# A change to a kernel

A Trainium2 kernel in raw Bass. Each change is traced through the code before it is run; then its result is given, and at the end why.

## The inputs

From the reference program:

~~~python
kernel_name = 'mk_vit_tower_d1_tok_img256_94b556'
~~~

The reference program's inputs, by name, type and shape:

~~~text
x: float32 [8, 3, 512, 512]
L0_tok_Wp: float32 [768, 256]
L0_tok_bp: float32 [256]
L0_tok_W1: float32 [2, 256]
L0_tok_b1: float32 [256]
L0_tok_W2: float32 [256, 256]
L0_tok_b2: float32 [256]
L0_attn_ln_gamma: float32 [256]
L0_attn_ln_beta: float32 [256]
L0_attn_W_qkv: float32 [768, 256]
L0_attn_W_gate: float32 [256, 256]
L0_attn_b_gate: float32 [256]
L0_attn_W_final: float32 [256, 256]
L0_attn_b_final: float32 [256]
L0_ffn_W1: float32 [256, 1024]
L0_ffn_b1: float32 [1024]
L0_ffn_Wg: float32 [1024, 8]
L0_ffn_bg: float32 [8]
L0_ffn_Wd: float32 [8, 1024, 256]
L0_ffn_bd: float32 [8, 256]
~~~

## The kernel

This version passes the check below. Parts that the changes do not touch are left out, as marked.

~~~python
from contextlib import ExitStack
import concourse.bass as bass
from concourse import mybir
F32 = mybir.dt.float32
F32R = mybir.dt.float32r
I32 = mybir.dt.int32
ALU = mybir.AluOpType
ACT = mybir.ActivationFunctionType
AX_X = mybir.AxisListType.X
P = 128
IMAGES = 8
TOKENS = 1024
TILES = TOKENS // P
ALL_TILES = IMAGES * TILES
D = 256
DC = D // P
KC = 3 * 16 * 16 // P
HALF = TOKENS // 2
HEADS, HD = 8, 32
GROUPS = HEADS // 4
STEPS = HEADS * TILES
HID = 1024
HC = HID // P
EXPERTS = 8
SLOTS = ALL_TILES + EXPERTS
GROUP = 4
SORT_GROUPS = SLOTS // GROUP
G_STEPS = STEPS // GROUPS
PR = 8
SR = 2
O_BANK, SPARE = 4, 6
EPS = 1e-5
SCALE = float(HD) ** -0.5
def vit_layer_kernel(nc, x, w_patch, pos_in, pos_w1, pos_w2, pos_bias, ln_gamma, ln_beta, w_qk, w_v,
                     w_gate, b_gate, w_final, b_final, w_ffn1, b_ffn1, w_router, b_router, w_down,
                     b_down, identity, upper, rank, slot_start, token_id, out):
    xn_rows = nc.dram_tensor("xn_rows", (ALL_TILES * P, D), F32).ap()
    h_rows = nc.dram_tensor("h_rows", (ALL_TILES * P, D), F32).ap()
    y_rows = nc.dram_tensor("y_rows", (SLOTS * P, D), F32).ap()
    sorted_ids = nc.dram_tensor("sorted_ids", (SLOTS * P, 1), I32).ap()
# ... lines 41 to 44 left out
    with ExitStack() as ctx:
        def sem(name):
            return ctx.enter_context(nc.semaphore(name))
        def tensor(stack, name, shape, dt=F32):
            return stack.enter_context(nc.sbuf_tensor(name, shape, dt))
        ps = ctx.enter_context(nc.psum_tensor("ps", [P, 8, 512], F32))
# ... lines 51 to 59 left out
        wg = tensor(sa, "wg", [P, DC, D])
# ... lines 61 to 73 left out
        at = tensor(sa, "at", [P, DC, TOKENS])
# ... lines 75 to 78 left out
        vs = tensor(sa, "vs", [P, 2, 4, HD])
        pr = tensor(sa, "pr", [P, PR, TOKENS])
# ... lines 81 to 89 left out
        gate = tensor(sa, "gate", [P, DC, TOKENS])
# ... lines 91 to 129 left out
        S = {}
# ... lines 131 to 140 left out
        def both(name):
            return S[name + "0"], S[name + "1"]
# ... lines 143 to 148 left out
        N_CONSTS = 18
        def wait(eng, name, value):
            if not isinstance(value, int) or value > 0:
                eng.wait_ge(S[name] if isinstance(name, str) else name, value)
        def hold(eng, name, value):
            if not isinstance(value, int):
                value = eng.to_reg(value)
                eng.wait_ge(S["setup"], 1)
            wait(eng, name, value)
        def over_images(eng, body):
            body(0, 0, False, True)
            with eng.Fori(0, (IMAGES - 2) // 2) as j:
                body(j * 2 + 1, 1, True, True)
                body(j * 2 + 2, 0, True, True)
            body(IMAGES - 1, (IMAGES - 1) % 2, True, False)
        def over_groups(eng, body):
            body(0, 0)
            body(1, 1)
            with eng.Fori(1, SORT_GROUPS // 2) as j:
                body(j * 2, 0)
                body(j * 2 + 1, 1)
        def over_pairs(eng, count, body):
            body(0)
            with eng.Fori(1, count) as j:
                body(j)
        QK1_AT = {m: divmod(m, 2) for m in range(8)}
        EMBED_AT = {8 + m: divmod(m, 3) for m in range(24)}
        GATE_AT = {G_STEPS + 2 + m: divmod(m, 2) for m in range(4)}
        TURN_AT = {G_STEPS + 6 + j: j for j in range(8)}
        QK0_AT = {G_STEPS + 15 + 3 * j + c: (j, c) for j in range(4) for c in range(2)}
        LOW1_AT = {k + 2: j for k, (j, c) in QK1_AT.items() if c == 1}
        LOW0_AT = {k + 2: j for k, (j, c) in QK0_AT.items() if c == 1}
        NORM_AT = {2 + t: t for t in range(TILES)}
        INVERT_AT = {G_STEPS + 12 + 2 * q: q for q in range(8)}
        SCALE_AT = {4 * i + 5: i for i in range(15) if i != 7}
        WEIGH_AT = {4 * i + 6 + j: (i, j) for i in range(15) if i != 7 for j in range(2)}
        assert max(EMBED_AT) < G_STEPS and max(LOW0_AT) < STEPS
        block = ctx.enter_context(nc.Block())
        @block.sync
        def _(sp):
            for dst, src in ((posin, pos_in), (posw1, pos_w1), (posw2, pos_w2), (posbias, pos_bias),
                             (wp[:], w_patch), (ident[:], identity), (vecs[:, 0, :], ln_gamma),
                             (vecs[:, 1, :], ln_beta), (vecs[:, 2, :], b_gate), (wqk[:], w_qk), (wv[:], w_v),
                             (wg[:], w_gate), (wfin[:], w_final), (bfin[:], b_final), (wf1[:], w_ffn1),
                             (bf1[:], b_ffn1), (wr[:], w_router), (pick[:], rank[:, 0, EXPERTS:])):
                sp.dma_start(dst, src).then_inc(S["consts"], 16)
            sp.dma_start(sorted_ids.rearrange("(p q) o -> p (q o)", p=P), token_id[:, ALL_TILES:]
                         ).then_inc(S["ids_zero"], 16)
            def load_tile(b, t):
                sp.dma_start(xt[:, t % 2], x[b, t]).then_inc(x_in[t % 2], 16)
            def load_rest(b):
                for t in range(2, TILES):
                    hold(sp, "emb_mm", b * TILES + t - 1)
                    load_tile(b, t)
            def load_stack(b, g):
                hold(sp, "qk_lo", b * 8 + 4 * (g + 1))
                hold(sp, "score_mm", b * STEPS + g * G_STEPS)
                for hh in range(4):
                    for r in range(3):
                        src = slice(32 * hh, 32 * hh + 32)
                        dst = slice(32 * r, 32 * r + 32)
                        sp.dma_start(stq[dst, hh, :].bitcast(F32), qk[src, 0, r % 2, :].bitcast(F32)
                                     ).then_inc(stacked[g], 16)
                        sp.dma_start(stk[dst, hh, :].bitcast(F32), qk[src, 1, r // 2, :].bitcast(F32)
                                     ).then_inc(stacked[g], 16)
            load_tile(0, 0)
            load_tile(0, 1)
            load_rest(0)
            def image(b, par, before, after):
                load_stack(b, 0)
                if after:
                    for t in range(2):
                        hold(sp, "emb_mm", b * TILES + 7 + t)
                        load_tile(b + 1, t)
                    load_rest(b + 1)
                load_stack(b, 1)
            over_images(sp, image)
            sp.wait_ge(S["lg_done"], 2 * IMAGES)
            sp.wait_ge(S["h_out"], 16 * IMAGES)
            sp.wait_ge(S["xn_out"], 16 * IMAGES)
            for dst, src in ((up[:], upper), (rnk[:], rank[:, :, 0:EXPERTS]), (brt[:], b_router),
                             (sst[:], slot_start), (tid[:], token_id[:, 0:ALL_TILES]), (bd[:], b_down)):
# ... lines 231 to 236 left out
            def rows_out(g, i):
                hold(sp, "y_ready", g * 2 + 2)
                sp.dma_start(y_view[g], yo[:, i]).then_inc(y_out[i], 16)
            over_groups(sp, rows_out)
            def tokens_out(j):
                for i in range(2):
                    hold(sp, "o_ready", j * 2 + i - 1)
                    sp.dma_start(hr[:, i], h_view[j * 2 + i]).then_inc(hr_in[i], 16)
                for i in range(2):
                    hold(sp, "o_ready", j * 2 + i + 1)
                    sp.dma_start(out_view[j * 2 + i], yg[:, i]).then_inc(o_out[i], 16)
            over_pairs(sp, IMAGES // 2, tokens_out)
            for i in range(2):
                sp.wait_ge(o_out[i], 16 * (IMAGES // 2))
                sp.wait_ge(y_out[i], 16 * (SORT_GROUPS // 2))
        @block.gpsimd
        def _(pool):
            nc.gpsimd.memset(half_neg[:], -0.5).then_inc(S["pow_ready"], 1)
            pool.wait_ge(S["pow_ready"], 1)
            def root(ln, b):
                hold(pool, f"var{ln}", b + 1)
                nc.gpsimd.tensor_scalar(vare[:, ln - 1], mv[:, ln - 1, :, 1], EPS, None, ALU.add
                                        ).then_inc(S[f"eps{ln}"], 1)
                wait(pool, f"eps{ln}", b + 1)
                nc.gpsimd.tensor_tensor(rstd[:, ln - 1], vare[:, ln - 1], half_neg[:], ALU.pow
                                        ).then_inc(S[f"rstd{ln}"], 1)
            def front(b, par):
                root(1, b)
                root(2, b)
                h = hres[:, par]
                hold(pool, "n_ready", b + 1)
                nc.gpsimd.tensor_tensor(h, h, a[:], ALU.add).then_inc(S["h_sum"], 1)
                wait(pool, "h_sum", b + 1)
                nc.gpsimd.tensor_tensor(h, h, bfin[:, None, :].broadcast_to([P, TILES, D]), ALU.add
                                        ).then_inc(S["ha_ready"], 1)
            def add_one(b, c):
                for hf in range(2):
                    piece = gate[:, c, hf * HALF:(hf + 1) * HALF]
                    hold(pool, "g_exp", b * 4 + 2 * c + hf + 1)
                    nc.gpsimd.tensor_scalar(piece, piece, 1.0, None, ALU.add).then_inc(S["g_one"], 1)
            def store_rear(b, par):
                hold(pool, "fin_h", b * 4 + 4)
                nc.gpsimd.dma_start(h_view[b], hres[:, par]).then_inc(S["h_out"], 16)
                hold(pool, "xn_ready", b + 1)
                nc.gpsimd.dma_start(xn_view[b], n[:]).then_inc(S["xn_out"], 16)
            front(0, 0)
            def image(b, par, before, after):
                if before:
                    root(3, b - 1)
                add_one(b, 0)
                if before:
                    store_rear(b - 1, 1 - par)
                if after:
                    front(b + 1, 1 - par)
                add_one(b, 1)
            over_images(pool, image)
            root(3, IMAGES - 1)
            store_rear(IMAGES - 1, (IMAGES - 1) % 2)
            pool.wait_ge(S["ids_zero"], 16)
            def place_ids(j):
                for i in range(2):
                    hold(pool, "inv_stage", j * 2 + i + 1)
                    for k in range(8):
                        nc.gpsimd.indirect_dma_start(
                            sorted_ids, bass.IndirectOffsetOnAxis(inv_pos[:, i, k:k + 1], 0),
                            inv_tok[:, i, k:k + 1], None).then_inc(inv_out[i], 16)
            over_pairs(pool, ALL_TILES // 16, place_ids)
            pool.wait_ge(S["inv_in"], 16)
            def gather_rows(g, i):
                hold(pool, "gt_mm", g * 2 - 2)
                nc.gpsimd.tensor_copy(idx[:, i], inv[:, bass.ds(g * GROUP, GROUP)]).then_inc(S["idx_ready"], 1)
                hold(pool, "idx_ready", g + 1)
                for t in range(GROUP):
                    nc.gpsimd.indirect_dma_start(
                        xg[:, i, t, :], None, xn_rows,
                        bass.IndirectOffsetOnAxis(idx[:, i, t:t + 1], 0)).then_inc(xg_in[i], 16)
            over_groups(pool, gather_rows)
            for i in range(2):
                pool.wait_ge(y_out[i], 16 * (SORT_GROUPS // 2))
            def gather_tokens(j):
                for i in range(2):
                    hold(pool, o_out[i], j * 16)
                    nc.gpsimd.tensor_copy(back[:, i], place_i[:, bass.ds(j * 16 + 8 * i, 8)]
                                          ).then_inc(S["back_idx"], 1)
                    hold(pool, "back_idx", j * 2 + i + 1)
                    for k in range(8):
                        nc.gpsimd.indirect_dma_start(
                            yg[:, i, k, :], None, y_rows,
                            bass.IndirectOffsetOnAxis(back[:, i, k:k + 1], 0)).then_inc(yg_in[i], 16)
            over_pairs(pool, IMAGES // 2, gather_tokens)
        @block.tensor
        def _(pe):
            mm = nc.tensor.matmul
            def spare(j):
                return ps[:, SPARE + j % 2, :]
            pe.wait_ge(S["consts"], 16 * N_CONSTS)
            for c in range(DC):
                for hf in range(2):
                    mm(ps[:, 2 * c + hf, :], posw1[:, c * P:(c + 1) * P], posin[:, hf * HALF:(hf + 1) * HALF],
                       start=True, stop=True).then_inc(S["pos_mm"], 1)
            pe.wait_ge(S["pos_relu"], 4)
            pe.wait_ge(S["setup"], 1)
            for t in range(TILES):
                o = ps[:, 4 + t // 2, (t % 2) * D:(t % 2 + 1) * D]
                for c in range(DC):
                    mm(o, posr[:, c, t * P:(t + 1) * P], posw2[:, c, :], start=(c == 0), stop=False, skip_group_check=True)
                mm(o, ones[0:2, :], posbias, start=False, stop=True, skip_group_check=True).then_inc(S["pos_mm2"], 1)
            pe.wait_ge(S["pos_done"], 4)
            def embed(b, t, part):
                if part == 0:
                    wait(pe, x_in[t % 2], b * 64 + 16 * (t // 2 + 1))
                    if t >= 2:
                        wait(pe, "emb_h", b * TILES + t - 1)
                for k in range(2 * part, 2 * part + 2):
                    last = mm(spare(t)[:, 0:D], xt[:, t % 2, k, :], wp[:, k, :], start=(k == 0), stop=(k == KC - 1))
                if part == 2:
                    last.then_inc(S["emb_mm"], 1)
            def turn(b, j):
                hf, w = j // 4, j % 4
                wait(pe, "n_ready", b + 1)
                if j >= 2:
                    wait(pe, "tr_read", b * 8 + j - 1)
                src, c = (n, a)[w // 2], w % 2
                for t in range(4):
                    last = nc.tensor.transpose(spare(j)[:, t * P:(t + 1) * P],
                                               src[:, 4 * hf + t, c * P:(c + 1) * P], ident[:])
                last.then_inc(S["tr_mm"], 1)
            def project(b, g, j, c):
                hf, w = j // 2, j % 2
                if j >= 2 and c == 0:
                    wait(pe, "qk_lo", b * 8 + 4 * g + j - 1)
                last = mm(spare(j), wqk[:, c, w * D + g * P:w * D + (g + 1) * P],
                          nt[:, c, hf * HALF:(hf + 1) * HALF], start=(c == 0), stop=(c == DC - 1))
                if c == DC - 1:
                    last.then_inc(S["qk_mm"], 1)
            def score(b, k):
                g, i, hh = k // G_STEPS, (k % G_STEPS) // 4, k % 4
                if k % G_STEPS == 0:
                    wait(pe, stacked[g], (b * 24 + 24) * 16)
                if k >= SR:
                    wait(pe, "exp_done", b * STEPS + k - SR + 1)
                for j in range(2):
                    last = mm(ps[:, 2 * (k % SR) + j, :], stq[:, hh, i * P:(i + 1) * P],
                              stk[:, hh, j * 512:(j + 1) * 512], start=True, stop=True)
                last.then_inc(S["score_mm"], 1)
            def weigh(b, gi, j):
                i = gi % TILES
                if j == 0:
                    wait(pe, "vs_ready", b * 16 + gi + 1)
                    if i == 0:
                        wait(pe, "og_ready", b * 4 + 2 * (gi // TILES))
                for hh in range(4):
                    last = mm(ps[32 * hh:32 * hh + 32, O_BANK + j, :], vs[:, gi % 2, hh, :],
                              pr[:, (4 * gi + hh) % PR, j * 512:(j + 1) * 512],
                              start=(i == 0), stop=(i == TILES - 1))
                if j == 1:
                    last.then_inc(S["pv_mm"], 1)
            def values(b, pair):
                if pair == 0:
                    wait(pe, "qk_lo", b * 8 + 4)
                for j in (2 * pair, 2 * pair + 1):
                    if j >= 2:
                        wait(pe, "v_read", b * 4 + j - 1)
                    for t in range(2):
                        for c in range(DC):
                            last = mm(spare(j)[:, t * D:(t + 1) * D], nt[:, c, (2 * j + t) * P:(2 * j + t + 1) * P],
                                      wv[:, c, :], start=(c == 0), stop=(c == DC - 1), skip_group_check=True)
                    last.then_inc(S["v_mm"], 1)
            def gates(b, c2, hf, c):
                last = mm(spare(hf), wg[:, c, c2 * P:(c2 + 1) * P],
                          at[:, c, hf * HALF:(hf + 1) * HALF], start=(c == 0), stop=(c == DC - 1))
                if c == DC - 1:
                    last.then_inc(S["g_mm"], 1)
            def final(b):
                wait(pe, "og_ready", b * 4 + 4)
                for j in range(4):
                    if j >= 2:
                        wait(pe, "fin_h", b * 4 + j - 1)
                    elif isinstance(b, int) and b == IMAGES - 1:
                        wait(pe, "g_exp", b * 4 + 3 + j)
                    else:
                        wait(pe, "v_read", b * 4 + 7 + j)
                    for t in range(2):
                        for c in range(DC):
                            last = mm(spare(j)[:, t * D:(t + 1) * D], gate[:, c, (2 * j + t) * P:(2 * j + t + 1) * P],
                                      wfin[:, c, :], start=(c == 0), stop=(c == DC - 1), skip_group_check=True)
                    last.then_inc(S["fin_mm"], 1)
            def norm_turn(b):
                wait(pe, "xn_ready", b + 1)
                for j in range(4):
                    hf, c = j // 2, j % 2
                    if j >= 2:
                        wait(pe, "xt_read", b * 4 + j - 1)
                    for t in range(4):
                        last = nc.tensor.transpose(spare(j)[:, t * P:(t + 1) * P],
                                                   n[:, 4 * hf + t, c * P:(c + 1) * P], ident[:])
                    last.then_inc(S["xt_mm"], 1)
            def hidden(b, hf, k, bank):
                for c in range(DC):
                    last = mm(spare(bank), wf1[:, c, k * P:(k + 1) * P], nt[:, c, hf * HALF:(hf + 1) * HALF],
                              start=(c == 0), stop=(c == DC - 1))
                last.then_inc(S["ff_mm"], 1)
            def partial_logits(b, hf, bank):
                wait(pe, "ff_act", b * 16 + 8 * hf + 8)
                for k in range(HC):
                    cg = 32 * (k % 4)
                    last = mm(spare(bank)[cg:cg + 32, :], wr[:, k, :], ht[:, k, :], start=(k < 4), stop=(k >= 4))
                last.then_inc(S["lg_mm"], 1)
            def turn_logits(b, hf, bank):
                wait(pe, "lt_ready", b * 2 + hf + 1)
                for t in range(4):
                    last = mm(spare(bank)[:, t * EXPERTS:(t + 1) * EXPERTS], lt[:, t * P:(t + 1) * P], pick[:],
                              start=True, stop=True)
                last.then_inc(S["lg2_mm"], 1)
            def router(b):
                for k in range(HC):
                    if k == 0:
                        wait(pe, "xt_read", b * 4 + 4)
                    if k >= 2:
                        wait(pe, "ff_act", b * 16 + k - 1)
                    hidden(b, 0, k, k)
                partial_logits(b, 0, 0)
                hidden(b, 1, 0, 1)
                turn_logits(b, 0, 0)
                for k in range(1, HC):
                    if k == 2:
                        wait(pe, "lg_done", b * 2 + 1)
                    else:
                        wait(pe, "ff_act", b * 16 + 8 + (k - 1 if k > 2 else 1))
                    hidden(b, 1, k, 1 if k == 1 else k)
            def front_start(b):
                for t in range(TILES):
                    for part in range(3):
                        embed(b, t, part)
                wait(pe, "emb_h", b * TILES + TILES)
                for j in range(8):
                    turn(b, j)
                wait(pe, "tr_read", b * 8 + 8)
                for j in range(4):
                    for c in range(DC):
                        project(b, 0, j, c)
            front_start(0)
            def image(b, par, before, after):
                values(b, 0)
                if before:
                    weigh(b - 1, 15, 0)
                    weigh(b - 1, 15, 1)
                values(b, 1)
                if before:
                    final(b - 1)
                for hf in range(2):
                    if before:
                        wait(pe, "fin_h", b * 4 - 1 + hf)
                    else:
                        wait(pe, "v_read", b * 4 + 3 + hf)
                    for c in range(DC):
                        gates(b, 0, hf, c)
                for k in range(STEPS):
                    if k == G_STEPS:
                        if after:
                            wait(pe, "emb_h", (b + 1) * TILES + TILES)
                        else:
                            wait(pe, "qk_lo", b * 8 + 8)
                        if before:
                            norm_turn(b - 1)
                        weigh(b, 7, 0)
                        weigh(b, 7, 1)
                        if before:
                            router(b - 1)
                    score(b, k)
                    if before and k == G_STEPS:
                        partial_logits(b - 1, 1, 0)
                    if before and k == G_STEPS + 1:
                        turn_logits(b - 1, 1, 1)
                    if k in QK1_AT:
                        j, c = QK1_AT[k]
                        if j < 2 and c == 0:
                            wait(pe, "g_exp", b * 4 + 1 + j)
                        project(b, 1, j, c)
                    if after and k in EMBED_AT:
                        t, part = EMBED_AT[k]
                        if t < 2 and part == 0:
                            wait(pe, "qk_lo", b * 8 + 7 + t)
                        embed(b + 1, t, part)
                    if k in GATE_AT:
                        hf, c = GATE_AT[k]
                        if before and hf == 0 and c == 0:
                            wait(pe, "lg_done", b * 2)
                        gates(b, 1, hf, c)
                    if after and k in TURN_AT:
                        if TURN_AT[k] < 2:
                            wait(pe, "g_exp", b * 4 + 3 + TURN_AT[k])
                        turn(b + 1, TURN_AT[k])
                    if after and k in QK0_AT:
                        j, c = QK0_AT[k]
                        if j == 0 and c == 0:
                            wait(pe, "tr_read", b * 8 + 16)
                        project(b + 1, 0, j, c)
                    if k in WEIGH_AT:
                        weigh(b, *WEIGH_AT[k])
            over_images(pe, image)
            weigh(IMAGES - 1, 15, 0)
            weigh(IMAGES - 1, 15, 1)
            final(IMAGES - 1)
            pe.wait_ge(S["fin_h"], IMAGES * 4)
            norm_turn(IMAGES - 1)
            router(IMAGES - 1)
            partial_logits(IMAGES - 1, 1, 0)
            turn_logits(IMAGES - 1, 1, 1)
            pe.wait_ge(S["r_oh"], 1)
            pe.wait_ge(S["c_consts"], 16 * 6)
            oh_flat = oh[:].rearrange("p t e -> p (t e)")
            mm(ps[:, 0, :], up[:], oh_flat, start=True, stop=True)
            mm(ps[:, 1, :], ones[:], oh_flat, start=True, stop=True).then_inc(S["r_mm"], 1)
            pe.wait_ge(S["slots_ready"], 1)
            pe.wait_ge(S["wd_in"], 16 * EXPERTS)
            def group_hidden(g, i):
                wait(pe, xg_in[i], g * 32 + 64 if i == 0 else g * 32 + 32)
                for c in range(DC):
                    wait(pe, "gt_read", g * 2 + c - 1)
                    for t in range(GROUP):
                        last = nc.tensor.transpose(ps[:, c, t * P:(t + 1) * P],
                                                   xg[:, i, t, c * P:(c + 1) * P], ident[:])
                    last.then_inc(S["gt_mm"], 1)
                wait(pe, "gt_read", g * 2 + 2)
                for k in range(HC):
                    wait(pe, "gf_act", g * 8 + k - 3)
                    for c in range(DC):
                        last = mm(ps[:, 2 + k % 4, :], wf1[:, c, k * P:(k + 1) * P], xgt[:, i, c, :],
                                  start=(c == 0), stop=(c == DC - 1))
                    last.then_inc(S["gf_mm"], 1)
# ... lines 568 to 590 left out
        def _(act):
            actv = nc.scalar.activation
            def spare(j):
                return ps[:, SPARE + j % 2, :]
            for j in range(4):
                act.wait_ge(S["pos_mm"], j + 1)
                actv(posr[:, j // 2, (j % 2) * HALF:(j % 2 + 1) * HALF], ps[:, j, :], ACT.Relu).then_inc(S["pos_relu"], 1)
            for j in range(4):
                act.wait_ge(S["pos_mm2"], 2 * j + 2)
                actv(posb[:, 2 * j:2 * j + 2, :].rearrange("p t d -> p (t d)"), ps[:, 4 + j, :], ACT.Identity
                     ).then_inc(S["pos_done"], 1)
            def turned(b, j):
                hf, w = j // 4, j % 4
                wait(act, "tr_mm", b * 8 + j + 1)
                if w < 2:
                    actv(nt[:, w, hf * HALF:(hf + 1) * HALF], spare(j), ACT.Identity,
                         bias=beta[:, w:w + 1], scale=gamma[:, w:w + 1]).then_inc(S["tr_read"], 1)
                else:
                    actv(at[:, w - 2, hf * HALF:(hf + 1) * HALF], spare(j), ACT.Identity).then_inc(S["tr_read"], 1)
            def high(b, g, j):
                hf, w = j // 2, j % 2
                wait(act, "qk_mm", b * 8 + 4 * g + j + 1)
                if j == 0:
                    if g == 0:
                        wait(act, stacked[1], b * 24 * 16)
                    else:
                        wait(act, stacked[0], (b * 24 + 24) * 16)
                actv(qk[:, w, 0, hf * HALF:(hf + 1) * HALF], spare(j), ACT.Identity,
                     scale=(SCALE if w == 0 else 1.0)).then_inc(S["qk_hi"], 1)
            def gated_exp(b, c, hf):
                wait(act, "g_mm", b * 4 + 2 * c + hf + 1)
                actv(gate[:, c, hf * HALF:(hf + 1) * HALF], spare(hf), ACT.Exp,
                     bias=nbgate[:, c:c + 1], scale=-1.0).then_inc(S["g_exp"], 1)
            def router(b):
                for j in range(4):
                    wait(act, "xt_mm", b * 4 + j + 1)
                    actv(nt[:, j % 2, (j // 2) * HALF:(j // 2 + 1) * HALF], spare(j), ACT.Identity).then_inc(S["xt_read"], 1)
                for hf in range(2):
                    for k in range(HC):
                        bank = 1 if hf == 1 and k == 0 else k
                        wait(act, "ff_mm", b * 16 + 8 * hf + k + 1)
                        if hf == 1:
                            wait(act, "lg_mm", b * 2 + 1)
                        actv(ht[:, k, :], spare(bank), ACT.Gelu, bias=bf1[:, k:k + 1]).then_inc(S["ff_act"], 1)
            for j in range(8):
                turned(0, j)
            for j in range(4):
                high(0, 0, j)
            def image(b, par, before, after):
                for j in range(4):
                    wait(act, "v_mm", b * 4 + j + 1)
                    wait(act, "vs_ready", b * 16)
                    actv(v[:, 2 * j:2 * j + 2, :].rearrange("p t d -> p (t d)"), spare(j), ACT.Identity
                         ).then_inc(S["v_read"], 1)
                if before:
                    wait(act, "fin_mm", b * 4)
                for hf in range(2):
                    gated_exp(b, 0, hf)
                for k in range(STEPS):
                    if k == G_STEPS and before:
                        router(b - 1)
                    wait(act, "max_done", b * STEPS + k + 1)
                    if k >= PR:
                        wait(act, "pv_mm", b * 16 + (k - PR) // 4 + 1)
                    actv(pr[:, k % PR, :], ps[:, 2 * (k % SR):2 * (k % SR) + 2, :].rearrange("p a n -> p (a n)"),
                         ACT.Exp, bias=nmax[:, k % 16:k % 16 + 1], accum_out=rsum[:, k % 16:k % 16 + 1]
                         ).then_inc(S["exp_done"], 1)
                    if after and k in TURN_AT:
                        turned(b + 1, TURN_AT[k])
                    if k in QK1_AT and QK1_AT[k][1] == 1:
                        high(b, 1, QK1_AT[k][0])
                    if k in GATE_AT and GATE_AT[k][1] == 1:
                        gated_exp(b, 1, GATE_AT[k][0])
                    if after and k in QK0_AT and QK0_AT[k][1] == 1:
                        high(b + 1, 0, QK0_AT[k][0])
            over_images(act, image)
            router(IMAGES - 1)
            act.wait_ge(S["r_exp"], 1)
            actv(ee[:], ee[:], ACT.Exp).then_inc(S["r_exp"], 1)
            def group_hidden(g, i):
                for k in range(HC):
                    wait(act, "gf_mm", g * 8 + k + 1)
                    if k == 0:
                        wait(act, "y_mm", g * 2 - 2)
                    actv(hg[:, i, k, :], ps[:, 2 + k % 4, :], ACT.Gelu, bias=bf1[:, k:k + 1]).then_inc(S["gf_act"], 1)
            over_groups(act, group_hidden)
        @block.vector
        def _(dve):
            V = nc.vector
            def spare(j):
                return ps[:, SPARE + j % 2, :]
            V.memset(ones[:], 1.0).then_inc(S["setup"], 1)
            dve.wait_ge(S["consts"], 16 * N_CONSTS)
            V.tensor_scalar(nbgate[:], bgate, -1.0, None, ALU.mult).then_inc(S["setup"], 1)
            dve.wait_ge(S["setup"], 2)
            def stats(src, b, ln):
                for t in range(TILES):
                    last = V.bn_stats(bst[:, ln - 1, t, :], src[:, t, :])
                last.then_inc(S[f"stats{ln}"], 1)
                hold(dve, f"stats{ln}", b + 1)
                for t in range(TILES):
                    last = V.bn_aggr(mv[:, ln - 1, t, :], bst[:, ln - 1, t, :])
                last.then_inc(S[f"var{ln}"], 1)
            def normalise(dst, src, b, ln, done):
                hold(dve, f"rstd{ln}", b + 1)
                for t in range(TILES):
                    last = V.tensor_scalar(dst[:, t, :], src[:, t, :], mv[:, ln - 1, t, 0:1],
                                           rstd[:, ln - 1, t:t + 1], ALU.subtract, ALU.mult)
                last.then_inc(S[done], 1)
            def embedded(b, par, t):
                wait(dve, "emb_mm", b * TILES + t + 1)
                if t == 0:
                    wait(dve, "h_out", b * 16 - 16)
                V.tensor_tensor(hres[:, par, t, :], spare(t)[:, 0:D], posb[:, t, :], ALU.add).then_inc(S["emb_h"], 1)
            def norm_1(b, par):
                wait(dve, "emb_h", b * TILES + TILES)
                stats(hres[:, par], b, 1)
                normalise(a, hres[:, par], b, 1, "a_ready")
            def stats_2(b):
                wait(dve, "a_ready", b + 1)
                stats(a, b, 2)
            def norm_2(b, before):
                if before:
                    wait(dve, "xn_out", b * 16 - 16)
                    wait(dve, "xt_mm", b * 4 - 4)
                normalise(n, a, b, 2, "n_ready")
            def low(b, g, j):
                hf, w = j // 2, j % 2
                wait(dve, "qk_hi", b * 8 + 4 * g + j + 1)
                V.scalar_tensor_tensor(
                    qk[:, w, 1, hf * HALF:(hf + 1) * HALF], spare(j), SCALE if w == 0 else 1.0,
                    qk[:, w, 0, hf * HALF:(hf + 1) * HALF].bitcast(F32), ALU.mult, ALU.subtract
                ).then_inc(S["qk_lo"], 1)
            def scale_v(b, gi):
                g, i = gi // TILES, gi % TILES
                col = (4 * gi) % 16
                wait(dve, "exp_done", b * STEPS + 4 * gi + 4)
                V.reciprocal(rinv[:, gi % 2, :], rsum[:, col:col + 4]).then_inc(S["rinv_done"], 1)
                wait(dve, "rinv_done", b * 16 + gi + 1)
                wait(dve, "pv_mm", b * 16 + gi - 1)
                V.tensor_tensor(vs[:, gi % 2], v[:, i, g * P:(g + 1) * P].rearrange("p (a d) -> p a d", a=4),
                                rinv[:, gi % 2, :, None].broadcast_to([P, 4, HD]), ALU.mult).then_inc(S["vs_ready"], 1)
            def invert(b, c, q):
                if q % 4 == 0:
                    wait(dve, "g_one", b * 4 + 2 * c + q // 4 + 1)
                piece = gate[:, c, q * P:(q + 1) * P]
                V.reciprocal(piece, piece).then_inc(S["g_ready"], 1)
            def gated(b, g):
                wait(dve, "pv_mm", b * 16 + 8 * (g + 1))
                wait(dve, "g_ready", b * 16 + 8 * (g + 1))
                for j in range(2):
                    piece = gate[:, g, j * 512:(j + 1) * 512]
                    V.tensor_tensor(piece, ps[:, O_BANK + j, :], piece, ALU.mult).then_inc(S["og_ready"], 1)
            def added(b, par):
                h = hres[:, par].rearrange("p t d -> p (t d)")
                wait(dve, "ha_ready", b + 1)
                for j in range(4):
                    wait(dve, "fin_mm", b * 4 + j + 1)
                    V.tensor_tensor(h[:, j * 512:(j + 1) * 512], h[:, j * 512:(j + 1) * 512], spare(j), ALU.add
                                    ).then_inc(S["fin_h"], 1)
            def stats_3(b, par):
                wait(dve, "fin_h", b * 4 + 4)
                stats(hres[:, par], b, 3)
            def norm_3(b, par, t):
                if t == 0:
                    wait(dve, "tr_mm", b * 8 + 16 if not isinstance(b, int) or b < IMAGES - 1 else b * 8 + 8)
                    hold(dve, "rstd3", b + 1)
                last = V.tensor_scalar(n[:, t, :], hres[:, par, t, :], mv[:, 2, t, 0:1], rstd[:, 2, t:t + 1],
                                       ALU.subtract, ALU.mult)
                if t == TILES - 1:
                    last.then_inc(S["xn_ready"], 1)
            def logit_sums(b, hf):
                wait(dve, "lg_mm", b * 2 + hf + 1)
                if hf == 1:
                    wait(dve, "lg2_mm", b * 2 + 1)
                V.tensor_copy(lt[:], spare(0)).then_inc(S["lt_ready"], 1)
            def keep_logits(b, hf):
                wait(dve, "lg2_mm", b * 2 + hf + 1)
                V.tensor_copy(logits[:, bass.ds(b * TILES + 4 * hf, 4), :],
                              spare(hf)[:, 0:4 * EXPERTS].rearrange("p (t e) -> p t e", e=EXPERTS)
                              ).then_inc(S["lg_done"], 1)
            for t in range(TILES):
# ... lines 773 to 778 left out
            def image(b, par, before, after):
                if before:
                    scale_v(b - 1, 15)
                    gated(b - 1, 1)
                    added(b - 1, 1 - par)
                    stats_3(b - 1, 1 - par)
                for k in range(STEPS):
                    if k == G_STEPS:
                        scale_v(b, 7)
                        if after:
                            norm_1(b + 1, 1 - par)
                            stats_2(b + 1)
                            norm_2(b + 1, before)
                        for q in range(8):
                            invert(b, 0, q)
                        gated(b, 0)
                        if before:
                            logit_sums(b - 1, 0)
                            keep_logits(b - 1, 0)
                    wait(dve, "score_mm", b * STEPS + k + 1)
                    V.reduce_max(nmax[:, k % 16:k % 16 + 1],
                                 ps[:, 2 * (k % SR):2 * (k % SR) + 2, :].rearrange("p a n -> p (a n)"),
                                 AX_X, negate=True).then_inc(S["max_done"], 1)
                    if before and k == G_STEPS:
                        logit_sums(b - 1, 1)
                    if before and k == G_STEPS + 1:
                        keep_logits(b - 1, 1)
                    if k in SCALE_AT:
                        scale_v(b, SCALE_AT[k])
                    if before and k in NORM_AT:
                        norm_3(b - 1, 1 - par, NORM_AT[k])
                    if k in INVERT_AT:
                        invert(b, 1, INVERT_AT[k])
                    if k in LOW1_AT:
                        low(b, 1, LOW1_AT[k])
                    if after and k in EMBED_AT and EMBED_AT[k][1] == 2:
                        embedded(b + 1, 1 - par, EMBED_AT[k][0])
                    if after and k in LOW0_AT:
                        low(b + 1, 0, LOW0_AT[k])
            over_images(dve, image)
            last_b, last_par = IMAGES - 1, (IMAGES - 1) % 2
            scale_v(last_b, 15)
            gated(last_b, 1)
            added(last_b, last_par)
            stats_3(last_b, last_par)
# ... lines 824 to 830 left out
            def link(ins):
                links[0] += 1
                ins.then_inc(S["chain"], 1)
                dve.wait_ge(S["chain"], links[0])
            wide = [P, ALL_TILES, EXPERTS]
            dve.wait_ge(S["lg_done"], 2 * IMAGES)
            dve.wait_ge(S["c_consts"], 16 * 6)
            link(V.tensor_tensor(logits[:], logits[:], brt[:], ALU.add))
# ... lines 839 to 866 left out
            def stage_ids(j):
                for i in range(2):
                    wait(dve, inv_out[i], j * 128)
                    V.tensor_copy(inv_tok[:, i], tid[:, bass.ds(j * 16 + 8 * i, 8)])
                    V.tensor_copy(inv_pos[:, i], place_a[:, 2, bass.ds(j * 16 + 8 * i, 8)]).then_inc(S["inv_stage"], 1)
# ... lines 872 to 879 left out
            def turned_rows(g, i):
                for c in range(DC):
                    wait(dve, "gt_mm", g * 2 + c + 1)
                    V.tensor_copy(xgt[:, i, c, :], ps[:, c, :]).then_inc(S["gt_read"], 1)
            def expert_rows(g, i):
                wait(dve, y_out[i], g * 8 if i == 0 else g * 8 - 8)
                for j in range(2):
                    wait(dve, "y_mm", g * 2 + j + 1)
                    V.tensor_copy(yo[:, i, 2 * j:2 * j + 2, :].rearrange("p t d -> p (t d)"), ps[:, 6 + j, :]
                                  ).then_inc(S["y_ready"], 1)
# ... lines 890 to 898 left out
            def finish(j):
                for i in range(2):
                    V.tensor_copy(pcol[:, i], prob[:, bass.ds(j * 16 + 8 * i, 8)]).then_inc(S["pcol_ready"], 1)
                    wait(dve, "pcol_ready", j * 2 + i + 1)
                    wait(dve, yg_in[i], j * 128 + 128)
                    wait(dve, hr_in[i], j * 16 + 16)
                    for k in range(8):
                        last = V.scalar_tensor_tensor(yg[:, i, k, :], yg[:, i, k, :], pcol[:, i, k:k + 1], hr[:, i, k, :],
                                                      ALU.mult, ALU.add)
                    last.then_inc(S["o_ready"], 1)
            over_pairs(dve, IMAGES // 2, finish)
def kernel(**inputs):
# ... lines 911 to 914 left out
    def chunked(w):
        return c(w.reshape(-1, P, w.shape[-1]).transpose(1, 0, 2))
# ... lines 917 to 921 left out
    pos_in = np.stack([np.repeat(grid, 32), np.tile(grid, 32), np.ones(TOKENS, f32)])
    w_qkv = a["L0_attn_W_qkv"].T
    router = np.concatenate([a["L0_ffn_Wg"], np.zeros((HID, 32 - EXPERTS), f32)], 1)
    pick = np.tile(np.concatenate([np.eye(EXPERTS, dtype=f32), np.zeros((32 - EXPERTS, EXPERTS), f32)]), (4, 1))
    rank = np.tile((EXPERTS - np.arange(EXPERTS, dtype=f32)), (P, ALL_TILES, 1))
# ... lines 927 to 929 left out
    arrays = {
# ... lines 931 to 943 left out
        "b_final": c(np.tile(a["L0_attn_b_final"], (P, 1))),
# ... lines 945 to 947 left out
        "b_router": c(np.tile(a["L0_ffn_bg"], (P, ALL_TILES, 1))),
# ... lines 949 to 953 left out
        "slot_start": c(np.tile(np.arange(SLOTS, dtype=f32) * P, (P, 1))),
# ... lines 955 to 957 left out
    aps = [nc.dram_tensor(k, v.shape, mybir.dt.from_np(v.dtype), kind="ExternalInput").ap() for k, v in arrays.items()]
    aps.append(nc.dram_tensor("out", (IMAGES, TOKENS, D), F32, kind="ExternalOutput").ap())
# ... lines 960 to 963 left out
~~~

## The check

Each version is built for the chip and then run in the instruction-level simulator with its race detector on. The run must end, and the outputs must be finite and agree with the reference within bounds. A version can fail by a data race, a semaphore race, a deadlock, NaN or inf, wrong values, a read of memory that it has not written, or a refusal by the build. The simulator fills memory that was never written with NaN and refuses most reads of bytes that still belong to an earlier tile. The race detector takes semaphore waits and drains, with what follows from them, as order. Queue order serves between TensorE's matmuls and transposes, except in the row-tile case below; on another engine it does not order a compute instruction's write after an earlier compute instruction's read, whatever the distance. It also counts as data races, when nothing orders them, two engines on one PSUM bank and 32-partition quadrant, reads included; two matmuls from different row tiles of one tiling mode into one bank and quadrant; and two Pool instructions in which different Q7 cores both read or both write the same 16 partitions, the cores being counted from each operand's start partition. A wait on an engine's compute instruction covers its earlier compute instructions. Most reads of SBUF or PSUM bytes last written under another tensor's name are refused, padding included.

## Change 1, to the kernel above

~~~diff
--- before.py
+++ after.py
@@ -173,15 +173,14 @@
                 body(j)
         QK1_AT = {m: divmod(m, 2) for m in range(8)}
         EMBED_AT = {8 + m: divmod(m, 3) for m in range(24)}
-        GATE_AT = {G_STEPS + 2 + m: divmod(m, 2) for m in range(4)}
-        TURN_AT = {G_STEPS + 6 + j: j for j in range(8)}
-        QK0_AT = {G_STEPS + 15 + 3 * j + c: (j, c) for j in range(4) for c in range(2)}
+        TURN_AT = {G_STEPS + 3 + j: j for j in range(8)}
+        QK0_AT = {G_STEPS + 13 + 3 * j + c: (j, c) for j in range(4) for c in range(2)}
         LOW1_AT = {k + 2: j for k, (j, c) in QK1_AT.items() if c == 1}
         LOW0_AT = {k + 2: j for k, (j, c) in QK0_AT.items() if c == 1}
         NORM_AT = {2 + t: t for t in range(TILES)}
-        INVERT_AT = {G_STEPS + 12 + 2 * q: q for q in range(8)}
-        SCALE_AT = {4 * i + 5: i for i in range(15) if i != 7}
-        WEIGH_AT = {4 * i + 6 + j: (i, j) for i in range(15) if i != 7 for j in range(2)}
+        INVERT_AT = {11 + 2 * q: q for q in range(8)}
+        SCALE_AT = {4 * i + 4: i for i in range(15) if i != 7}
+        WEIGH_AT = {4 * i + 5 + j: (i, j) for i in range(15) if i != 7 for j in range(4)}
         assert max(EMBED_AT) < G_STEPS and max(LOW0_AT) < STEPS
         block = ctx.enter_context(nc.Block())
         @block.sync
@@ -269,10 +268,10 @@
                 wait(pool, "h_sum", b + 1)
                 nc.gpsimd.tensor_tensor(h, h, bfin[:, None, :].broadcast_to([P, TILES, D]), ALU.add
                                         ).then_inc(S["ha_ready"], 1)
-            def add_one(b, c):
-                for hf in range(2):
-                    piece = gate[:, c, hf * HALF:(hf + 1) * HALF]
-                    hold(pool, "g_exp", b * 4 + 2 * c + hf + 1)
+            def add_one(b):
+                for j in range(4):
+                    piece = gate[:, j // 2, (j % 2) * HALF:(j % 2 + 1) * HALF]
+                    hold(pool, "g_exp", b * 4 + j + 1)
                     nc.gpsimd.tensor_scalar(piece, piece, 1.0, None, ALU.add).then_inc(S["g_one"], 1)
             def store_rear(b, par):
                 hold(pool, "fin_h", b * 4 + 4)
@@ -283,12 +282,11 @@
             def image(b, par, before, after):
                 if before:
                     root(3, b - 1)
-                add_one(b, 0)
+                add_one(b)
                 if before:
                     store_rear(b - 1, 1 - par)
                 if after:
                     front(b + 1, 1 - par)
-                add_one(b, 1)
             over_images(pool, image)
             root(3, IMAGES - 1)
             store_rear(IMAGES - 1, (IMAGES - 1) % 2)
@@ -386,10 +384,10 @@
                     if i == 0:
                         wait(pe, "og_ready", b * 4 + 2 * (gi // TILES))
                 for hh in range(4):
-                    last = mm(ps[32 * hh:32 * hh + 32, O_BANK + j, :], vs[:, gi % 2, hh, :],
-                              pr[:, (4 * gi + hh) % PR, j * 512:(j + 1) * 512],
-                              start=(i == 0), stop=(i == TILES - 1))
-                if j == 1:
+                    last = mm(ps[32 * hh:32 * hh + 32, O_BANK + j // 2, (j % 2) * D:(j % 2 + 1) * D], vs[:, gi % 2, hh, :],
+                              pr[:, (4 * gi + hh) % PR, j * D:(j + 1) * D],
+                              start=(i == 0), stop=(i == TILES - 1), skip_group_check=True)
+                if j == 3:
                     last.then_inc(S["pv_mm"], 1)
             def values(b, pair):
                 if pair == 0:
@@ -402,19 +400,17 @@
                             last = mm(spare(j)[:, t * D:(t + 1) * D], nt[:, c, (2 * j + t) * P:(2 * j + t + 1) * P],
                                       wv[:, c, :], start=(c == 0), stop=(c == DC - 1), skip_group_check=True)
                     last.then_inc(S["v_mm"], 1)
-            def gates(b, c2, hf, c):
-                last = mm(spare(hf), wg[:, c, c2 * P:(c2 + 1) * P],
-                          at[:, c, hf * HALF:(hf + 1) * HALF], start=(c == 0), stop=(c == DC - 1))
-                if c == DC - 1:
-                    last.then_inc(S["g_mm"], 1)
+            def gates(b, c2, hf):
+                for c in range(DC):
+                    last = mm(spare(hf), wg[:, c, c2 * P:(c2 + 1) * P],
+                              at[:, c, hf * HALF:(hf + 1) * HALF], start=(c == 0), stop=(c == DC - 1))
+                last.then_inc(S["g_mm"], 1)
             def final(b):
                 wait(pe, "og_ready", b * 4 + 4)
                 for j in range(4):
                     if j >= 2:
                         wait(pe, "fin_h", b * 4 + j - 1)
-                    elif isinstance(b, int) and b == IMAGES - 1:
-                        wait(pe, "g_exp", b * 4 + 3 + j)
-                    else:
+                    elif not isinstance(b, int) or b < IMAGES - 1:
                         wait(pe, "v_read", b * 4 + 7 + j)
                     for t in range(2):
                         for c in range(DC):
@@ -479,18 +475,19 @@
             def image(b, par, before, after):
                 values(b, 0)
                 if before:
-                    weigh(b - 1, 15, 0)
-                    weigh(b - 1, 15, 1)
+                    for j in range(4):
+                        weigh(b - 1, 15, j)
                 values(b, 1)
                 if before:
                     final(b - 1)
-                for hf in range(2):
-                    if before:
-                        wait(pe, "fin_h", b * 4 - 1 + hf)
+                for j in range(4):
+                    if j >= 2:
+                        wait(pe, "g_exp", b * 4 + j - 1)
+                    elif before:
+                        wait(pe, "fin_h", b * 4 - 1 + j)
                     else:
-                        wait(pe, "v_read", b * 4 + 3 + hf)
-                    for c in range(DC):
-                        gates(b, 0, hf, c)
+                        wait(pe, "v_read", b * 4 + 3 + j)
+                    gates(b, j // 2, j % 2)
                 for k in range(STEPS):
                     if k == G_STEPS:
                         if after:
@@ -499,8 +496,8 @@
                             wait(pe, "qk_lo", b * 8 + 8)
                         if before:
                             norm_turn(b - 1)
-                        weigh(b, 7, 0)
-                        weigh(b, 7, 1)
+                        for j in range(4):
+                            weigh(b, 7, j)
                         if before:
                             router(b - 1)
                     score(b, k)
@@ -511,21 +508,16 @@
                     if k in QK1_AT:
                         j, c = QK1_AT[k]
                         if j < 2 and c == 0:
-                            wait(pe, "g_exp", b * 4 + 1 + j)
+                            wait(pe, "g_exp", b * 4 + 3 + j)
                         project(b, 1, j, c)
                     if after and k in EMBED_AT:
                         t, part = EMBED_AT[k]
                         if t < 2 and part == 0:
                             wait(pe, "qk_lo", b * 8 + 7 + t)
                         embed(b + 1, t, part)
-                    if k in GATE_AT:
-                        hf, c = GATE_AT[k]
-                        if before and hf == 0 and c == 0:
+                    if after and k in TURN_AT:
+                        if before and TURN_AT[k] == 0:
                             wait(pe, "lg_done", b * 2)
-                        gates(b, 1, hf, c)
-                    if after and k in TURN_AT:
-                        if TURN_AT[k] < 2:
-                            wait(pe, "g_exp", b * 4 + 3 + TURN_AT[k])
                         turn(b + 1, TURN_AT[k])
                     if after and k in QK0_AT:
                         j, c = QK0_AT[k]
@@ -535,8 +527,8 @@
                     if k in WEIGH_AT:
                         weigh(b, *WEIGH_AT[k])
             over_images(pe, image)
-            weigh(IMAGES - 1, 15, 0)
-            weigh(IMAGES - 1, 15, 1)
+            for j in range(4):
+                weigh(IMAGES - 1, 15, j)
             final(IMAGES - 1)
             pe.wait_ge(S["fin_h"], IMAGES * 4)
             norm_turn(IMAGES - 1)
@@ -644,8 +636,8 @@
                          ).then_inc(S["v_read"], 1)
                 if before:
                     wait(act, "fin_mm", b * 4)
-                for hf in range(2):
-                    gated_exp(b, 0, hf)
+                for j in range(4):
+                    gated_exp(b, j // 2, j % 2)
                 for k in range(STEPS):
                     if k == G_STEPS and before:
                         router(b - 1)
@@ -659,8 +651,6 @@
                         turned(b + 1, TURN_AT[k])
                     if k in QK1_AT and QK1_AT[k][1] == 1:
                         high(b, 1, QK1_AT[k][0])
-                    if k in GATE_AT and GATE_AT[k][1] == 1:
-                        gated_exp(b, 1, GATE_AT[k][0])
                     if after and k in QK0_AT and QK0_AT[k][1] == 1:
                         high(b + 1, 0, QK0_AT[k][0])
             over_images(act, image)
@@ -789,12 +779,12 @@
                             norm_1(b + 1, 1 - par)
                             stats_2(b + 1)
                             norm_2(b + 1, before)
-                        for q in range(8):
-                            invert(b, 0, q)
                         gated(b, 0)
                         if before:
                             logit_sums(b - 1, 0)
                             keep_logits(b - 1, 0)
+                        for q in range(8):
+                            invert(b, 1, q)
                     wait(dve, "score_mm", b * STEPS + k + 1)
                     V.reduce_max(nmax[:, k % 16:k % 16 + 1],
                                  ps[:, 2 * (k % SR):2 * (k % SR) + 2, :].rearrange("p a n -> p (a n)"),
@@ -808,7 +798,7 @@
                     if before and k in NORM_AT:
                         norm_3(b - 1, 1 - par, NORM_AT[k])
                     if k in INVERT_AT:
-                        invert(b, 1, INVERT_AT[k])
+                        invert(b, 0, INVERT_AT[k])
                     if k in LOW1_AT:
                         low(b, 1, LOW1_AT[k])
                     if after and k in EMBED_AT and EMBED_AT[k][1] == 2:
~~~

### Trace

1. The diff, in order.
 - Schedules: `GATE_AT` is removed. `TURN_AT`, `QK0_AT`, `INVERT_AT` and `SCALE_AT` move. `WEIGH_AT` now has four parts per `i`, at `4 * i + 5 + j`.
 - Pool: `add_one(b)` covers all four gate pieces at once, touching `g_exp` and `g_one`.
 - `weigh`: quarter pieces of 256 columns at bank `O_BANK + j // 2`, column `(j % 2) * D`; `pv_mm` is incremented at `j == 3`.
 - `gates` does both `c` at once. `final` loses the last-image `g_exp` wait.
 - PE `image`: four gates at the start; `weigh(b - 1, 15, j)` and `weigh(b, 7, j)` loop over four; the waits at QK1 and TURN change. The tail does four weighs.
 - ACT: four `gated_exp` at the image start, none later.
 - DVE: `invert(b, 1, q)` at `G_STEPS` after `gated(b, 0)`; `invert(b, 0, q)` at `INVERT_AT`.

2. Schedule keys with numbers. `STEPS = HEADS * TILES` = 64, `GROUPS` = 2, `G_STEPS` = 32.
 - `TURN_AT`: 35..42.
 - `QK0_AT`: 45, 46, 48, 49, 51, 52, 54, 55. `LOW0_AT`: 48, 51, 54, 57, below 64, so the assert holds.
 - `INVERT_AT`: 11, 13, ..., 25.
 - `SCALE_AT`: 4, 8, ..., 28, then 36, ..., 60.
 - `WEIGH_AT`: `i = 0` gives 5..8, `i = 5` gives 25..28, `i = 6` gives 29..32, `i = 8` gives 37..40, `i = 13` gives 57..60, `i = 14` gives 61..64.
 Two keys need attention: 32 for (6, 3) and 64 for (14, 3).

3. Pool's merged `add_one`. Does it wait for something that is issued only after it? ACT issues all four `gated_exp` before its step loop, in the order c = 0 hf 0, 1, then c = 1 hf 0, 1. Piece `j` is `gate[:, j // 2, ...]` and waits for `b * 4 + j + 1`, which matches. DVE's `invert(b, c, q)` waits `g_one` at `b * 4 + 2 * c + q // 4 + 1`: 1 and 2 for c = 0, 3 and 4 for c = 1. The counts fit.

4. Gates at the image start, image 0. PE: j = 0 waits `v_read` 3, j = 1 waits 4, j = 2 waits `g_exp` 1, j = 3 waits `g_exp` 2. Each spare bank has been read before its reuse. `project(b, 1, 0, 0)` waits `g_exp` 3, and j = 1 at k = 2 waits 4, so both banks are free. For a later image, does `gated_exp` of c = 1 overwrite `gate` while `final(b - 1)` reads it? `wait(act, "fin_mm", b * 4)` precedes all four, so it does not. In `turned`, `at` is overwritten after ACT has waited `g_mm` up to `b * 4 + 4`, hence after both gate reads.

5. `final` without the last-image wait: its first two banks were last read by ACT or DVE earlier in that image. For the last image the last printed users of the spare banks are `turn_logits(b - 1, 1, 1)` and `partial_logits`, read by DVE in `logit_sums` and `keep_logits`. `final` waits `og_ready` `b * 4 + 4`, from DVE's `gated(last_b, 1)`, after those on DVE, and a wait on an engine's compute instruction covers its earlier compute instructions. This closes.

6. `gated(b, 0)` waits `g_ready` `b * 16 + 8`. The eight inverts of c = 0 at k = 11..25 supply that; `gated(b, 1)` needs 16, supplied by the eight at k = 32.

7. `scale_v` at k = 4i + 4 waits `exp_done` 4i + 4, the step before the `reduce_max` just issued. ACT's step 4i + 3 needs only `max_done` 4i + 4, already given, so nothing circular arises. For `pr` slots, ACT at k = 8 waits `pv_mm` 1, given by weigh (0, 3) at PE k = 8; that weigh needs `vs_ready` 1 from k = 4. Progress is possible through k = 31: ACT at k = 28..31 needs 6, and (5, 3) is at 28.

8. Key 32, image 0. At `k == G_STEPS` PE issues `weigh(b, 7, 0..3)` first, then `score(b, 32)`, then `weigh(b, 6, 3)`. `pv_mm` goes 6, 7 (from gi = 7), 8 (from gi = 6). Could ACT's exp 32, which waits for 7, overwrite `pr[:, 0]` while (6, 3) still reads it? It also waits `max_done` 33, and DVE's `reduce_max` for 32 comes after `gated(b, 0)`, which waits `pv_mm` 8. The race closes in image 0, and PE is not blocked, since `score(0, 32)` needs only `exp_done` 31.

9. Key 32 with `before` true, image 1. PE runs `router(b - 1)` between `weigh(b, 7, ...)` and `score(b, 32)`. Inside it `turn_logits(b, 0, 0)` waits `lt_ready`, which DVE raises in `logit_sums(b - 1, 0)`, issued after `gated(b, 0)`. That waits for the eighth `pv_mm` of the image, from `weigh(b, 6, 3)`, queued on PE behind the router. PE and DVE would wait on each other.

10. Key 64. The loop is `for k in range(STEPS)`, so k ends at 63 and `weigh(b, 14, 3)` is never issued in any image. Its `pv_mm` increment is lost. In image 0 the increments are gi = 0..13: 14 in all. ACT at k = 63 needs (63 - 8) // 4 + 1 = 14, so image 0 finishes. In image 1 `scale_v(0, 15)` waits 0 + 15 - 1 = 14 and passes, and `weigh(0, 15, 3)` brings `pv_mm` to 15. Then `gated(0, 1)` waits `pv_mm` 16. PE goes on to `values(1, 1)` and `final(0)`, which waits `og_ready` 4 from that `gated`. No other line raises `pv_mm`, so both engines stop. This precedes step 9.

11. The quartered accumulation. For i = 0, j = 0 and j = 1 both use `start=True` in bank 4, on the same quadrant for each `hh`. The Trainium skill's page on PSUM states that such a start clears the written bits of the whole 2 KiB bank in that quadrant. So j = 1 clears the bits of columns 0..255, and at i = 1 the j = 0 matmul overwrites instead of adding, dropping the first tile's share. `skip_group_check=True` keeps the group check silent. These values are finite and wrong, but are compared only if the run ends.

12. Weighing. Step 11 would give wrong outputs, but the stop in step 10 is certain on every schedule and comes before any comparison. No unordered access was found on the printed lines ahead of it. The forecast is a deadlock in image 1, with DVE waiting for `pv_mm` 16 at a count of 15 and PE waiting for `og_ready`.

Verdict before the run: it deadlocks (chance of passing: 2 in 100).

### Result

The version deadlocked.

~~~text
DeadlockException: Deadlock detected!
simulate(): machine quiescent with 7 timeline(s) still parked — deadlock:
  Core 0: DVE waits for PE, PE waits for DVE.
  The program has branches, so an instruction said to be still to come may never run.
  Core 0: DVE is stuck at I-8222 (EventSemaphore, just before kernel.py:733): pv_mm (Sem146) is 15 and must be >= 16. PE I-1932 (Matmult, kernel.py:387) adds 1 on each pass of its loop, and PE is stuck in that loop at I-1955; 45 more instructions would add to it.
  Core 0: PE is stuck at I-1955 (RegisterAlu, just before kernel.py:417): og_ready (Sem147) is 2 and must be >= 4. DVE I-8223 (TensorTensor, kernel.py:733) would add 1, but comes 1 instruction after I-8222, where DVE is stuck; 13 more instructions would add to it.
  Core 0: PL is stuck at I-640 (TensorScalarPtr, kernel.py:257): var3 (Sem115) is 0 and must be >= 1. DVE I-8264 (BNStatsAggregate, kernel.py:682) would add 1, but comes 28 instructions after I-8222, where DVE is stuck; 3 more instructions would add to it.
  Core 0: SP is stuck at I-10087 (FusedRegOps, just before kernel.py:197): emb_mm (Sem108) is 16 and must be >= 17. PE I-2118 (Matmult, kernel.py:349) would add 1, but comes 103 instructions after I-1955, where PE is stuck; 15 more instructions would add to it.
  Core 0: ACT is stuck at I-6356 (EventSemaphore, just before kernel.py:614): fin_mm (Sem148) is 0 and must be >= 4. PE I-1960 (Matmult, kernel.py:417) would add 1, but comes 4 instructions after I-1955, where PE is stuck; 15 more instructions would add to it.
~~~

## Trying a fix

Step 10 found the fault: `pv_mm` stays at 15 of 16 because key 64 drops `weigh(0, 14, 3)`. Step 9's key 32 comes from the same offset, and step 11's second `start` also needs mending. Moving `WEIGH_AT` forward by one step cures both keys.

~~~diff
--- before.py
+++ after.py
@@ -181,5 +181,5 @@
         INVERT_AT = {11 + 2 * q: q for q in range(8)}
         SCALE_AT = {4 * i + 4: i for i in range(15) if i != 7}
-        WEIGH_AT = {4 * i + 5 + j: (i, j) for i in range(15) if i != 7 for j in range(4)}
+        WEIGH_AT = {4 * i + 4 + j: (i, j) for i in range(15) if i != 7 for j in range(4)}
         assert max(EMBED_AT) < G_STEPS and max(LOW0_AT) < STEPS
         block = ctx.enter_context(nc.Block())
@@ -387,5 +387,5 @@
                     last = mm(ps[32 * hh:32 * hh + 32, O_BANK + j // 2, (j % 2) * D:(j % 2 + 1) * D], vs[:, gi % 2, hh, :],
                               pr[:, (4 * gi + hh) % PR, j * D:(j + 1) * D],
-                              start=(i == 0), stop=(i == TILES - 1), skip_group_check=True)
+                              start=(i == 0 and j % 2 == 0), stop=(i == TILES - 1), skip_group_check=True)
                 if j == 3:
                     last.then_inc(S["pv_mm"], 1)
~~~

The keys of `i` = 6 and 14 become 28..31 and 60..63, so all 16 increments come in order. `weigh(b, i, 0)` follows `score(b, 4 * i + 4)`, all that `scale_v` needs at that step, so no circle forms. Even `j` clears a bank's bits once; odd `j` overwrites its own cleared columns, then accumulates. The risk is a fault in the moved gates or in `final` without its wait, hidden by the early stop; the recounted waits make that unlikely. Chance of passing: 88 in 100.

The patched version passed the check.

The run confirms that the fault is cured: the patched version ran to its end with right values, though it was not run on a chip. No wait is added. It gives up the one-step gap between `scale_v` and the first part of `weigh`. The forecast's "all that `scale_v` needs at that step" is false: it also waits for `exp_done` and `pv_mm`. Another place, not run, is to move (6, 3) to just before `weigh(b, 7, j)` and (14, 3) to just before `weigh(b - 1, 15, j)`, and for the last image to just before `weigh(IMAGES - 1, 15, j)` in the tail.

## Why change 1 failed

The deciding rule, from the code, is that a wait needs an issued increment. Before the change two parts per `i` ended the table's halves at 31 and 63, inside the loop and ahead of the midpoint block. The two parts also accumulated in separate banks, `O_BANK + j`, so each could start its own. A chip would hang too, since nothing else raises `pv_mm`; this is not run on one.

The trace in hindsight. The forecast was right, and step 10 decided it: the message confirms both of its counts.

Step 8 is false in "`score(0, 32)` needs only `exp_done` 31": at k = 32 it also waits for `stacked[1]` at 24 * 16 = 384. Step 7's "needs only `max_done` 4i + 4" is likewise too strong from i = 2 on, since ACT also waits for `pv_mm` from k = 8; the step's next sentence takes that wait up, so its conclusion stands.

Two further faults were named. Step 9's was not reached; step 11's matmuls ran in image 0, but the run ended before any comparison. Step 9's cycle is absent from the patched version, which issues (6, 3) at 31. Step 11's lost partial sums are absent too, since only even `j` starts at `i == 0`. The runs did not show either fault by itself: the failing version stopped first, and the patch mended both together with the lost increment.

To carry over. When work is split into more parts placed by a step-keyed table, check that the largest key stays inside the loop and, at each midpoint block, that the last part is not queued behind a wait that depends on its increment. When one accumulation is split into column pieces that are open together in a PSUM bank and quadrant, check that no matmul there after the first sets `start` while a piece has still to accumulate.
